# A change to a kernel

A Trainium2 kernel in raw Bass for eight cores. Each change is traced through the code before it is run; then its result is given, and at the end why.

## The inputs

From the reference program:

~~~python
kernel_name = 'mk_conv_preact_d2_conv_nhwc192_0cebe4'
~~~

The reference program's inputs, by name, type and shape, before any split over the cores:

~~~text
x: float32 [64, 56, 56, 192]
L0_conv_qkv_w: float32 [192, 576]
L0_conv_qkv_b: float32 [576]
L0_conv_proj_w: float32 [192, 192]
L0_conv_proj_b: float32 [192]
L0_conv_rel_table: float32 [169, 6]
L1_conv_w: float32 [3, 3, 1, 192]
L1_conv_b: float32 [192]
~~~

## The kernel

This version passes the check below. Parts that the changes do not touch are left out, as marked.

~~~python
import concourse.bass as bass
from concourse import mybir
from contextlib import ExitStack
CORES = 8
BATCH, HH, WW, CH = 64, 56, 56, 192
IMAGES = BATCH // CORES
WS, SHIFT, HEADS = 7, 3, 6
HD = CH // HEADS
STRIPS = HH // WS
WIN = WW // WS
L = WS * WS
TOK = WIN * L
PIX = HH * WW
ALL = IMAGES * STRIPS
MAIN = 128
TAIL = CH - MAIN
WP = 64
WN = 50
NX = 3
GROUP = CH // 32
EPS = 1e-5
LAG_STATS, LAG_NORM, LAG_SCORES, LAG_OUT, LAG_PROJ, LAG_CONV, LAG_TAIL = -11, -1, 1, 2, 3, 14, 14
UNITS = HEADS // 2
PAIRS = WIN // 2
XW = 60
MAIN_ROWS = 59
# ... lines 27 to 33 stand in the diff
SHARES = 4
RING = 4
SCALE = float(HD) ** -0.5
def swin_conv_kernel(nc, x, wqkv, vecs, bias, mask, gavg, convw, ident_d, y_main, y_tail):
# ... lines 38 to 40 left out
    with ctx:
        def sb(name, shape, dt=f32):
            return ctx.enter_context(nc.sbuf_tensor(name, shape, dt))
        def sem(name):
            return ctx.enter_context(nc.semaphore(name))
        XS = PIX
        Xm = sb("Xm", [128, NX * XS])
# ... lines 48 to 58 left out
        V = sb("V", [128, 3, PAIRS, CH])
# ... lines 60 to 63 left out
        P = sb("P", [128, 2, UNITS * WIN * 64])
# ... lines 65 to 67 left out
        ym = sb("ym", [128, 2, (MAIN_STEP + 1) * WW])
        yt = sb("yt", [128, 2, TAIL_STEP * WW])
# ... lines 70 to 72 left out
        NW = 3 * CH
# ... lines 74 to 79 left out
        zeros = sb("zeros", [128, 2 * MAIN_ROWS])
        BM = sb("BM", [128, 2, UNITS, TOK])
# ... lines 82 to 84 left out
        ident = sb("ident", [128, 128])
# ... lines 86 to 97 left out
        avg = sb("avg", [128, 2, 2, 2])
# ... lines 99 to 101 left out
        mfill = sb("mfill", [128, 2])
        ms = sb("ms", [128, 2])
        mw = sb("mw", [128, 2])
        weff = sb("weff", [128, 2, 2, 9])
        b2 = sb("b2", [128, 2, 2])
        def bank(name, n=1):
            return ctx.enter_context(nc.psum_tensor(name, [128, n, 512], f32))
        psS, psC, psO, psR = bank("psS", 3), bank("psC"), bank("psO", 2), bank("psR", 2)
# ... lines 110 to 118 left out
        w_low = sem("w_low")
        bias_parts = sem("bias_parts")
        bias_ready = sem("bias_ready")
# ... lines 122 to 129 stand in the diff
        x_stats = sem("x_stats")
        normed = sem("normed")
        high = sem("high")
# ... lines 133 to 135 left out
        qk_out = sem("qk_out")
        v_out = sem("v_out")
# ... lines 138 to 147 left out
        pt_out = sem("pt_out")
# ... lines 149 to 152 left out
        resid = sem("resid")
# ... lines 154 to 156 left out
        taken = [sem("taken1"), sem("taken2")]
        gn = [sem("gn1"), sem("gn2")]
        fixed = sem("fixed")
        conv_m = sem("conv_m")
        conv_start = sem("conv_start")
        prods = sem("prods")
        conv_p = sem("conv_p")
        stored = [sem("stored0"), sem("stored1")]
        stored_t = [sem("stored_t0"), sem("stored_t1")]
        GN, GATHER = [6, 11], [3, 4]
        FIX = 12
        def upto(per, strip, part, last=ALL - 1):
            if strip < 0:
                return 0
            if strip > last:
                strip, part = last, per
            return strip * per + part
# ... lines 174 to 179 left out
        def xtail(n, r, p0=None, p1=None):
            p = 0 if r < STRIPS // 2 else 64
            p0, p1 = (p, p + 64) if p0 is None else (p0, p1)
            return Xt[p0:p1, bass.ds((n % NX) * (XS // 2) + r % (STRIPS // 2) * TOK, TOK)]
        def grid(buf, p0, p1, base, rows, r0, nr, c0, ncol):
            v = buf[p0:p1, bass.ds(base, rows * XW)]
            return v.rearrange("p (r c) -> p r c", c=XW)[:, r0:r0 + nr, c0:c0 + ncol]
        def x1main(n, r0, nr, c0, ncol):
            return grid(x1m, 0, 128, (n % 2) * (MAIN_ROWS * XW), MAIN_ROWS, r0, nr, c0, ncol)
        def x1tail(n, p0, p1, r0, nr, c0, ncol):
            return grid(x1t, p0, p1, (n % 2) * (TAIL_ROWS * XW), TAIL_ROWS, r0, nr, c0, ncol)
        def attended(tl):
            p1, c0 = (128, 0) if tl == 0 else (64, TOK // 2)
            return psO[0:p1, :, c0:c0 + TOK // 2].rearrange("p w (a i) -> p a w i", i=L)
        def by_pair(v):
            return v.rearrange("p (a w i) -> p a w i", w=2, i=L)
        def stage(t_img, r, lag):
            k = r - lag
# ... lines 198 to 205 stand in the diff
            return min(TAIL_STEP, TAIL_ROWS - 2 - q * TAIL_STEP)
        def product(q, i):
            return prod[:, i % RING, 0:tail_rows(q) * WW]
# ... lines 209 to 232 stand in the diff
                    slot(n, r)
        vq, vk, vv, vpj, vcv = (vec[:, i:i + 2] for i in (0, 2, 4, 6, 8))
        block = ctx.enter_context(nc.Block())
        @block.sync
        def _(sp):
            half, quarter = PIX // 2, 4 * TOK
            sp.dma_start(Xm[:, 0:quarter], x[0, 0:128, 0:quarter]).then_inc(x_first[0], 16)
            for p0, c0 in ((0, 0), (64, half)):
                sp.dma_start(Xt[p0:p0 + 64, 0:half], x[0, 128:192, c0:c0 + half]).then_inc(x_first[1], 16)
            sp.dma_start(Xm[:, quarter:PIX], x[0, 0:128, quarter:PIX]).then_inc(x_first[2], 16)
            def slot(n, r):
                m = n + 2
                if r == 2 and 1 <= m < IMAGES:
                    if m == 1:
                        sp.wait_ge(consts, 16 * CONSTS)
                    else:
                        sp.wait_ge(x_loaded, 48 * (m - 1))
# ... lines 250 to 261 stand in the diff
                                 yt[:, q % 2, 0:tail_rows(q) * WW]).then_inc(stored_t[q % 2], 16)
            def load(m):
                sp.dma_start(Xm[:, bass.ds((m % NX) * XS, PIX)], x[m, 0:128, :]).then_inc(x_loaded, 16)
                half = PIX // 2
                for p0, c0 in ((0, 0), (64, half)):
# ... lines 267 to 281 stand in the diff
            def mixed(out, wc, rhs_m, rhs_t, w_first):
                terms = ((wm[:, wc], rhs_m), (wth[:, wc], rhs_t), (wtl[:, wc], rhs_t))
                for i, (w, v) in enumerate(terms):
                    a, b = (w, v) if w_first else (v, w)
                    last = mm(out, a, b, start=(i == 0), stop=(i == 2))
                return last
            def fold():
                pe.wait_ge(consts, 16 * CONSTS)
                for tl, c0 in ((0, NW), (1, NW + 128)):
                    mm(psC[:, 0, ST0 + tl:ST0 + tl + 1], wm[:, c0:c0 + 128], vv[:, 0:1], start=True, stop=False)
                    last = mm(psC[:, 0, ST0 + tl:ST0 + tl + 1], wf[0:64, c0:c0 + 128], vv[0:64, 1:2], start=False, stop=True)
                last.then_inc(folded, 1)
            pe.wait_ge(groups_loaded, 16)
            pe.wait_ge(psum_clear, 1)
            def score(r, w, hd):
                q, k = (qt, kt) if hd in (3, 4) else (qm, km)
                p = 32 * (3 if hd == 5 else hd % 3)
                p0, c0 = 64 * (hd // 3), w * L
                return mm(psS[p0:p0 + L, hd % 3, c0:c0 + L], q[p:p + 32, r % 2, c0:c0 + L],
                          k[p:p + 32, r % 2, c0:c0 + L], start=True, stop=True)
            def scores(n, r):
# ... lines 303 to 306 left out
                for w in range(WIN):
                    done = score(r, w, 2)
# ... lines 309 to 316 left out
                for w in range(2, WIN):
                    done = score(r, w, 3)
                    if w == WIN - 1:
                        done.then_inc(s_done, 1)
                    done = score(r, w, 4)
# ... lines 322 to 336 left out
            def attend(n, r, u):
# ... lines 338 to 342 left out
                for pair in range(PAIRS):
                    for top in range(2):
                        hd = u + 3 * top
                        o0, c0 = 32 * (hd % 4), (hd // 4) * (TOK // 2) + pair * L
                        for w in range(2):
                            last = mm(psO[o0:o0 + 32, w, c0:c0 + L], V[64 * w:64 * w + L, g % 3, pair, 32 * hd:32 * hd + 32],
# ... lines 349 to 366 left out
            def values(n, r, i):
                g = gidx(n, r)
                pe.wait_ge(qk_out, upto(4, g, 2 * i + 2))
                for pr in range(2):
                    p = 2 * i + pr
                    last = mixed(psR[:, place(n, r, 3 + i), pr * CH:pr * CH + CH], slice(2 * CH, 3 * CH),
                                 windows(xn[:, r % 2, :], p), windows(xts[:, r % 2, :], p), False)
                last.then_inc(v_done, 1)
            def project(n, r, tl):
                g = gidx(n, r)
# ... lines 377 to 379 left out
                c0 = NW + 128 * tl
                mixed(psO[:, tl, 0:TOK], slice(c0, c0 + 128), om[:, :], ots[:, :], True).then_inc(proj_done, 1)
            def averages(k, n, i, b):
                src = t2[:, k, :] if i else mv[:, k, :, 0]
                if i:
                    pe.wait_ge(gn[k], upto(GN[k], n, 3, IMAGES - 1))
                else:
                    pe.wait_ge(gathered[k], upto(GATHER[k], n, GATHER[k], IMAGES - 1))
                pe.wait_ge(v_out, upto(2, gidx(*b) - 1, 2))
# ... lines 389 to 398 stand in the diff
                e1, e2 = stage(n, r, LAG_PROJ + 1), stage(n, r, LAG_PROJ + 2)
                if (n, r) == (-1, STRIPS - 1):
                    fold()
# ... lines 402 to 407 left out
                if live(*s):
                    scores(*s)
                if live(*e):
                    project(*e, 0)
                    project(*e, 1)
                if live(*b):
# ... lines 414 to 423 stand in the diff
                    averages(0, a1[0], 0, b)
                if closes(*a2):
                    averages(0, a2[0], 1, b)
                if live(*b):
                    qk(*b, 2)
                if live(*o):
# ... lines 430 to 457 stand in the diff
            act.dma_start(G[:, :, :], gavg).then_inc(groups_loaded, 16)
            for dst, src in ((vec[:, :], vecs), (wm[:, :], wqkv[0:128, :]),
                             (wf[0:64, :], wqkv[128:192, :]), (wf[64:128, :], wqkv[128:192, :]),
                             (b0[0:64, :, :], bias[0:64, 0:UNITS, :]), (b0[64:128, :, :], bias[64:128, UNITS:HEADS, :]),
                             (mk[:, :, 0, :], mask[:, :, 0, :]), (mk[0:64, :, 1, :], mask[64:128, :, 1, :]),
                             (mk[64:128, :, 1, :], mask[64:128, :, 1, :]), (cw[:, :, :], convw),
                             (ident[:, :], ident_d)):
                act.dma_start(dst, src).then_inc(consts, 16)
            def split_weights():
                act.wait_ge(consts, 16 * CONSTS)
                A(wth[:, :], wf, ACT.Copy).then_inc(w_high, 1)
            def take_averages(k, n, i, b):
                if live(*b):
                    act.wait_ge(qk_done, upto(3, gidx(*b), 3))
# ... lines 472 to 478 stand in the diff
                    act.wait_ge(gn[0], upto(GN[0], n, GN[0], IMAGES - 1))
                    if n:
                        act.wait_ge(x_loaded, 48 * n)
                if tl == 0:
                    act.wait_ge(v_done, upto(2, g - 2, 2))
                    A(tok(xn[:, r % 2, :]), wt(xmain(n, r)), ACT.Identity, scale=rs[:, 0, n % 2, 0:1],
                      bias=nb1[:, n % 2, 0:1]).then_inc(normed, 1)
                    return
                act.wait_ge(low_t, upto(1, g - 2, 1))
                p0 = 0 if r < STRIPS // 2 else 64
                A(wt(nt[:, r % 2, :]), wt(xtail(n, r)), ACT.Identity, scale=rs[p0:p0 + 64, 0, n % 2, 1:2],
                  bias=nb1[p0:p0 + 64, n % 2, 1:2]).then_inc(normed, 1)
            def split(n, r):
                g = gidx(n, r)
                act.wait_ge(normed, upto(2, g, 2))
                act.wait_ge(v_done, upto(2, g - 2, 2))
                A(tok(xts[0:64, r % 2, :]), wt(nt[:, r % 2, :]), ACT.Copy).then_inc(high, 1)
            def win50(v):
                return v.rearrange("p (w t) -> p w t", t=WN)[:, :, 0:L]
            def evacuate_qk(n, r, j):
# ... lines 499 to 502 left out
                if j == 0:
                    A(wt(qm[:, r % 2, :]), win50(psR[:, place(n, r, j), 0:WIN * WN]), ACT.Identity, scale=SCALE,
                      bias=bq[:, 0:1]).then_inc(qk_out, 1)
                elif j == 1:
                    A(wt(km[:, r % 2, :]), win50(psR[:, place(n, r, j), 0:WIN * WN]), ACT.Identity, bias=vk[:, 0:1]).then_inc(qk_out, 1)
                else:
                    A(wt(qt[:, r % 2, :]), win50(psR[0:64, place(n, r, j), 0:WIN * WN]), ACT.Identity, scale=SCALE,
                      bias=bq[0:64, 1:2]).then_inc(qk_out, 1)
                    A(wt(kt[:, r % 2, :]), win50(psR[64:128, place(n, r, j), 0:WIN * WN]), ACT.Identity,
                      bias=vec[64:128, 3:4]).then_inc(qk_out, 1)
# ... lines 513 to 519 left out
            def exponentials(n, r, u):
                g = gidx(n, r)
                act.wait_ge(centred, upto(3, g, u + 1))
                dst = P[:, r % 2, u * WIN * 64:(u + 1) * WIN * 64].rearrange("p (w j) -> p w j", j=64)[:, :, 0:L]
                A(dst, sT[:, u, :].rearrange("p (w j) -> p w j", j=L), ACT.Exp).then_inc(exped, 1)
            def evacuate_pt(n, r):
# ... lines 526 to 528 left out
                src = psS[:, :, :].rearrange("p u (s i) -> p (u s) i", i=64)[:, :, 0:L]
                A(PT[:, :, :].rearrange("p u (s i) -> p (u s) i", i=L), src, ACT.Copy).then_inc(pt_out, 1)
            def evacuate_o(n, r, tl):
                g = gidx(n, r)
                if tl == 0:
                    act.wait_ge(av_done, upto(3, g, 3))
                    act.wait_ge(proj_done, upto(2, g - 1, 2))
                    A(by_pair(om[:, :]), attended(0), ACT.Copy).then_inc(o_high, 1)
                    return
                A(by_pair(ots[0:64, :]), attended(1), ACT.Copy).then_inc(o_high, 1)
            def first_tap(n, r):
                g = gidx(n, r)
                if r == 0:
                    act.wait_ge(fixed, FIX * (n + 1))
                act.wait_ge(conv_m, 8 * g)
# ... lines 544 to 558 stand in the diff
                    if 8 * g + i >= RING:
                        act.wait_ge(conv_p, 8 * g + i - RING + 1)
                    tap = TAPS[1 + i]
                    A(product(q, i).rearrange("p (a b) -> p a b", b=WW), shifted(tap),
                      ACT.Copy, scale=weff[:, n % 2, 1, tap:tap + 1]).then_inc(prods, 1)
            def slot(n, r):
                s, o, b, c = stage(n, r, LAG_SCORES), stage(n, r, LAG_OUT), (n, r), stage(n, r, LAG_TAIL)
                m, cm = stage(n, r, LAG_NORM), stage(n, r, LAG_CONV)
                a1, a2 = stage(n, r, LAG_STATS + 1), stage(n, r, LAG_STATS + 2)
                e1, e2 = stage(n, r, LAG_PROJ + 1), stage(n, r, LAG_PROJ + 2)
                if (n, r) == (-1, STRIPS - 2):
                    split_weights()
# ... lines 571 to 584 stand in the diff
                if live(*b):
                    evacuate_qk(*b, 0)
                if live(*s):
                    exponentials(*s, 0)
                if live(*o):
                    evacuate_pt(*o)
                if live(*b):
                    evacuate_qk(*b, 1)
# ... lines 593 to 598 stand in the diff
                    take_averages(1, e2[0], 1, b)
                if closes(*a1):
                    take_averages(0, a1[0], 0, b)
                if closes(*a2):
                    take_averages(0, a2[0], 1, b)
                if live(*b):
                    evacuate_qk(*b, 2)
                if tail:
                    products(*c, c[1] % 2 * 2 + 1)
                if live(*o):
                    evacuate_o(*o, 0)
                    evacuate_o(*o, 1)
# ... lines 611 to 625 stand in the diff
            for buf in (xn[:, :, :], xts[:, :, :].bitcast(f32)):
                spare = buf.rearrange("p b (w t) -> p (b w) t", t=WP)[:, :, L:WP]
                nc.gpsimd.memset(spare, 0.0)
            for b in range(2):
                nc.gpsimd.memset(x1main(b, 54, 1, 0, XW), 0.0)
                nc.gpsimd.memset(x1tail(b, 0, 128, 26, 5, 0, XW), 0.0)
# ... lines 632 to 634 left out
            def tables():
                pool.wait_ge(consts, 16 * CONSTS)
                for row in range(2):
                    for u in range(UNITS):
                        TT(BM[:, row, u, 0:TOK - L].rearrange("p (w j) -> p w j", j=L),
                           b0[:, u, :].unsqueeze(1).to_broadcast([128, WIN - 1, L]),
                           mk[:, row, 0, :].unsqueeze(1).to_broadcast([128, WIN - 1, L]), ALU.add)
                    last = TT(BM[:, row, :, TOK - L:TOK], b0[:, :, :],
                              mk[:, row, 1, :].unsqueeze(1).to_broadcast([128, UNITS, L]), ALU.add)
                last.then_inc(bias_table, 1)
                pool.wait_ge(w_low, 1)
                pool.wait_ge(folded, 1)
                for b in range(2):
                    last = nc.gpsimd.memset(P[:, b, :].rearrange("p (s j) -> p s j", j=64)[:, :, L:64], 0.0)
                last.then_inc(p_clear, 1)
            def per_window(v):
                return v.unsqueeze(2).to_broadcast([128, WIN, L])
            def centre(n, r, u):
# ... lines 653 to 655 left out
                TT(v, v, per_window(mx[:, u, :]), ALU.subtract).then_inc(centred, 1)
            def normalise(n, r, u):
                g = gidx(n, r)
                pool.wait_ge(recip, upto(1, g, 1))
                v = P[:, r % 2, u * WIN * 64:(u + 1) * WIN * 64].rearrange("p (w j) -> p w j", j=64)[:, :, 0:L]
                TT(v, v, per_window(rc[:, u, :]), ALU.mult).then_inc(probs, 1)
            def low_tail(n, r):
                g = gidx(n, r)
                if g == 1:
                    pool.wait_ge(p_clear, 1)
                pool.wait_ge(high, upto(1, g, 1))
# ... lines 667 to 673 stand in the diff
                    if i:
                        pool.wait_ge(conv_p, 8 * g + i)
                    TT(acc, acc, product(q, i), ALU.add).then_inc(conv_p, 1)
            def after(k, n, done):
                pool.wait_ge(gn[k], upto(GN[k], n, done, IMAGES - 1))
            def second_moments(k, n):
                pool.wait_ge(taken[k], upto(2, n, 1, IMAGES - 1))
                TT(dv[:, k, :], mv[:, k, :, 0], avg[:, k, 0, :], ALU.add).then_inc(gn[k], 1)
                after(k, n, 1)
                TT(t2[:, k, :], dv[:, k, :], dv[:, k, :], ALU.mult).then_inc(gn[k], 1)
                after(k, n, 2)
                TT(t2[:, k, :], t2[:, k, :], mv[:, k, :, 1], ALU.add).then_inc(gn[k], 1)
            def inverse_deviations(k, n):
                pool.wait_ge(pool_ready, 1)
                pool.wait_ge(taken[k], upto(2, n, 2, IMAGES - 1))
                if k == 0:
                    pool.wait_ge(normed, upto(2, gidx(n - 2, STRIPS - 1), 2))
                TT(gve[:, k, :], avg[:, k, 1, :], eps[:, :], ALU.add).then_inc(gn[k], 1)
                after(k, n, 4)
                TT(rs[:, k, n % 2, :], gve[:, k, :], half[:, :], ALU.pow).then_inc(gn[k], 1)
# ... lines 694 to 714 left out
            def rows(n, R, C, fill, fixes, copy):
# ... lines 716 to 728 left out
                copy(x1tail(n, 64, 128, 30, 1, 0, XW), x1tail(n, 0, 64, 1, 1, 0, XW)).then_inc(fixed, 1)
                fixes(12)
            def pads(n, part):
                copy = nc.gpsimd.tensor_copy
                def fill(dst, rows, cols, tl, p0=0):
                    z = zeros[p0:128, 0:rows * cols].rearrange("p (r c) -> p r c", c=cols)
                    v = mfill[p0:128, tl:tl + 1].unsqueeze(2).to_broadcast([128 - p0, rows, cols])
                    TT(dst, z, v, ALU.subtract).then_inc(fixed, 1)
                def fixes(done):
                    pool.wait_ge(fixed, upto(FIX, n, done, IMAGES - 1))
                R, C = MAIN_ROWS, TAIL_ROWS
                if part:
                    return rows(n, R, C, fill, fixes, copy)
                after(1, n, 11)
                pool.wait_ge(resid, upto(4, gidx(n, STRIPS - 1), 4))
                copy(x1main(n, 1, R - 2, 1, 3), x1main(n, 1, R - 2, 57, 3)).then_inc(fixed, 1)
                copy(x1tail(n, 0, 128, 1, C - 2, 1, 3), x1tail(n, 0, 128, 1, C - 2, 57, 3)).then_inc(fixed, 1)
                fixes(1)
                fill(x1main(n, 0, R, 0, XW)[:, :, 0:58:57], R, 2, 0)
# ... lines 748 to 768 stand in the diff
                    normalise(*s, 1)
                    normalise(*s, 2)
                if live(*m):
# ... lines 772 to 777 stand in the diff
                    second_moments(0, a1[0])
                if closes(*a2):
# ... lines 780 to 790 stand in the diff
            v_.memset(zeros[:, :], 0.0)
            v_.memset(psS[:, :, 0:WIN * L], 0.0).then_inc(psum_clear, 1)
            dve.wait_ge(psum_clear, 1)
            def setup():
                dve.wait_ge(pool_ready, 1)
                dve.wait_ge(w_high, 1)
                v_.tensor_tensor(wtl[:, :], wf, wth[:, :].bitcast(f32), ALU.subtract).then_inc(w_low, 1)
                v_.tensor_scalar(bq[:, :], vq, SCALE, None, ALU.mult).then_inc(bias_ready, 1)
                v_.reduce_sum(wsum[:, :], cw[:, :, :], AX.X).then_inc(bias_ready, 1)
            def setup_projection():
                dve.wait_ge(folded, 1)
                v_.tensor_tensor(bp[:, :], psC[:, 0, ST0:ST0 + 2], vpj, ALU.add).then_inc(bias_parts, 1)
                dve.wait_ge(bias_parts, 1)
                v_.tensor_tensor(bpc[:, :], bp[:, :], vcv, ALU.add).then_inc(bias_ready, 1)
# ... lines 805 to 834 left out
            def sums(n, r):
                g = gidx(n, r)
                dve.wait_ge(exped, upto(3, g, 3))
                src = P[:, r % 2, :].rearrange("p (s j) -> p s j", j=64)[:, :, 0:L]
# ... lines 839 to 876 left out
            def x1_statistics(n, r, tail):
# ... lines 878 to 880 left out
                r0 = WS * r
                pad = r == STRIPS - 1
                p0 = 0 if r < STRIPS // 2 else 64
                row = 1 + r0 - (HALF if p0 else 0)
# ... lines 885 to 906 left out
            def convolve(n, r, i):
                g = gidx(n, r)
                acc = psC[:, 0, 0:main_rows(r) * WW].rearrange("p (a b) -> p a b", b=WW)
                tap = TAPS[i]
                v = x1main(n, MAIN_STEP * r + tap // 3, main_rows(r), tap % 3, WW)
                out = acc
                if i == 1:
                    dve.wait_ge(conv_start, g + 1)
                else:
                    dve.wait_ge(conv_m, 8 * g + i - 1)
                if i == 8:
                    out = ym[:, r % 2, 0:main_rows(r) * WW].rearrange("p (a b) -> p a b", b=WW)
                    if g >= 2:
                        dve.wait_ge(stored[r % 2], 16 * (g // 2))
                v_.scalar_tensor_tensor(out=out, in0=v, scalar=weff[:, n % 2, 0, tap:tap + 1], in1=acc,
                                        op0=ALU.mult, op1=ALU.add).then_inc(conv_m, 1)
            def slot(n, r):
                s, o, e = stage(n, r, LAG_SCORES), stage(n, r, LAG_OUT), stage(n, r, LAG_PROJ)
                a, c = stage(n, r, LAG_STATS), stage(n, r, LAG_CONV)
                if (n, r) == (-1, STRIPS - 2):
# ... lines 927 to 940 stand in the diff
                    residual(*e, 1)
                if conv:
                    convolve(*c, 2)
                if live(*e):
                    x1_statistics(*e, 0)
                if conv:
                    convolve(*c, 3)
                if live(*e):
                    x1_statistics(*e, 1)
                if closes(*e):
                    norm_gather(1, e[0])
                if conv:
                    convolve(*c, 4)
# ... lines 954 to 959 left out
                if conv:
                    convolve(*c, 6)
                if live(*a) and a[0] != 1:
                    x_statistics(*a, 0)
                    x_statistics(*a, 1)
                if n == 0 and 1 <= r <= STRIPS // 2:
# ... lines 966 to 968 left out
                if conv:
                    convolve(*c, 7)
                if live(*o):
                    o_lows(*o)
                if conv:
# ... lines 974 to 985 stand in the diff
    import numpy as _np
    import concourse.bacc as _bacc
# ... lines 988 to 991 left out
    xw = _np.ascontiguousarray(xs.reshape(BATCH, STRIPS, WS, WIN, WS, CH).transpose(0, 5, 1, 3, 2, 4)
                               ).reshape(CORES, IMAGES, CH, PIX)
# ... lines 994 to 1010 left out
    bias = _np.zeros((128, HEADS, L), f)
# ... lines 1012 to 1015 left out
    for row in range(2):
# ... lines 1017 to 1027 left out
    ident = _np.eye(128, dtype=f)
# ... lines 1029 to 1039 left out
    ym = _np.concatenate([_np.asarray(core["out_0"]) for core in r.results]).reshape(BATCH, 128, 57, WW)
    yt = _np.concatenate([_np.asarray(core["out_1"]) for core in r.results]).reshape(BATCH, 2, TAIL, 29, WW)
    main = _np.concatenate([ym[:, :, 54:], ym[:, :, :53]], axis=2)
    tail = _np.concatenate([yt[:, 1, :, 26:], yt[:, 0, :, :28], yt[:, 1, :, :25]], axis=2)
    y = _np.concatenate([main, tail], axis=1).transpose(0, 2, 3, 1)
    return _np.ascontiguousarray(y)
~~~

## The check

Each version is built for the chip and then run in the instruction-level simulator with its race detector on. The run must end, and the outputs must be finite and agree with the reference within bounds. A version can fail by a data race, a semaphore race, a deadlock, NaN or inf, wrong values, a read of memory that it has not written, or a refusal by the build. The simulator fills memory that was never written with NaN and refuses most reads of bytes that still belong to an earlier tile.

## Change 1, to the kernel above

~~~diff
--- before.py
+++ after.py
@@ -27,7 +27,8 @@
 HALF = 28
 TAIL_ROWS = 31
 TAPS = (4, 0, 1, 2, 3, 5, 6, 7, 8)
-MAIN_DRAIN, TAIL_DRAIN = 6, 2
+EARLY_MAIN, EARLY_TAIL = 3, 1
+PIECES, LAST_TAIL = 4, 2
 CONSTS = 11
 MAIN_STEP, TAIL_STEP = WS, 8
 STEPS = STRIPS // 2
@@ -122,8 +123,10 @@
         folded = sem("folded")
         p_clear = sem("p_clear")
         bias_table = sem("bias_table")
-        diag_main = sem("diag_main")
-        diag_tail = sem("diag_tail")
+        diag_early = sem("diag_early")
+        diag_late = sem("diag_late")
+        edges_main = sem("edges_main")
+        edges_tail = sem("edges_tail")
         drain_conv = sem("drain_conv")
         drain_out = sem("drain_out")
         drain_stored = sem("drain_stored")
@@ -198,8 +201,10 @@
             return t_img + k // STRIPS, k % STRIPS
         def live(n, r):
             return 0 <= n < IMAGES
-        def streamed(n, r, until):
-            return live(n, r) and not (n == IMAGES - 1 and r >= until)
+        def main_streamed(n, r):
+            return 0 <= n < IMAGES - 1 and not (n == IMAGES - 2 and r >= EARLY_MAIN)
+        def tail_streamed(n, r):
+            return 0 <= n < IMAGES - 1 and not (n == IMAGES - 2 and r >= 2 * EARLY_TAIL)
         def main_rows(q):
             return MAIN_STEP + (q == STRIPS - 1)
         def tail_rows(q):
@@ -209,24 +214,36 @@
         def step(n, r):
             return n * STEPS + r // 2
         LAST_STEP = IMAGES * STEPS - 1
+        def made(n, r):
+            return step(n, r) - (STEPS - EARLY_TAIL if n == IMAGES - 1 else 0)
+        STRIPS_DONE = (IMAGES - 2) * STRIPS + EARLY_MAIN
         def closes(n, r):
             return r == STRIPS - 1 and live(n, r)
         def place(n, r, k):
             return (5 * gidx(n, r) + k) % 2
         def gidx(n, r):
             return n * STRIPS + r
-        def parts(first, end, banks):
-            return [(r, min(8, end - r), bank) for r, bank in zip(range(first, end, 8), banks)]
-        drain_main = parts(MAIN_DRAIN * MAIN_STEP, MAIN_ROWS - 2, [psS[:, 1, :], psS[:, 2, :], psR[:, 1, :]])
-        drain_tail = parts(TAIL_DRAIN * TAIL_STEP, TAIL_ROWS - 2, [psR[:, 0, :], psO[:, 0, :]])
-        drain_list = [(False, *d) for d in drain_main] + [(True, *d) for d in drain_tail]
-        diag_at, drain_at = (IMAGES - 3) % NX * XS, (IMAGES - 2) % NX * XS
-        def drain_y(k):
-            base = drain_at + sum(d[2] for d in drain_list[:k]) * WW
-            return Xm[:, base:base + drain_list[k][2] * WW]
-        def diagonal(is_tail, tap):
-            base = diag_at + (9 * is_tail + tap) * 128
+        EARLY = [(IMAGES - 2, False, MAIN_STEP * r, main_rows(r)) for r in range(EARLY_MAIN, STRIPS)]
+        EARLY += [(IMAGES - 2, True, TAIL_STEP * q, tail_rows(q)) for q in range(EARLY_TAIL, STEPS)]
+        EARLY = [EARLY[i] for i in (0, 1, 5, 2, 6, 7, 3, 4)]
+        LATE = [(IMAGES - 1, False, r0, min(8, MAIN_ROWS - 2 - r0)) for r0 in range(PIECES * MAIN_STEP, MAIN_ROWS - 2, 8)]
+        LATE += [(IMAGES - 1, True, TAIL_STEP * q, tail_rows(q)) for q in range(LAST_TAIL, STEPS)]
+        JOBS = EARLY + LATE
+        def job_bank(k):
+            return psR[:, k % 2, 0:JOBS[k][3] * WW]
+        def job_y(k):
+            img, is_tail, row, nrows = JOBS[k]
+            if img == IMAGES - 1:
+                base = (IMAGES - 1) % NX * XS + sum(j[3] for j in JOBS[len(EARLY):k]) * WW
+                return Xm[:, base:base + nrows * WW]
+            if is_tail:
+                return yt[:, row // TAIL_STEP % 2, 0:nrows * WW]
+            return ym[:, row // MAIN_STEP % 2, 0:nrows * WW]
+        def diagonal(img, is_tail, tap):
+            base = (img - 1) % NX * XS + (9 * is_tail + tap) * 128
             return Xm[:, base:base + 128]
+        def piece_bank(p):
+            return psC[:, 0, 0:MAIN_STEP * WW] if p == 0 else psS[:, p - 1, 0:MAIN_STEP * WW]
         def schedule(slot):
             for n in range(-2, IMAGES + 2):
                 for r in range(STRIPS):
@@ -250,12 +267,12 @@
                     sp.wait_ge(resid, upto(4, gidx(m - NX, STRIPS - 1), 4))
                     load(m)
                 cn, cr = stage(n, r, LAG_CONV)
-                if streamed(cn, cr, MAIN_DRAIN):
+                if main_streamed(cn, cr):
                     sp.wait_ge(conv_m, 8 * (gidx(cn, cr) + 1))
                     sp.dma_start(y_main[cn, :, cr * MAIN_STEP * WW:(cr * MAIN_STEP + main_rows(cr)) * WW],
                                  ym[:, cr % 2, 0:main_rows(cr) * WW]).then_inc(stored[cr % 2], 16)
                 cn, cr = stage(n, r, LAG_TAIL)
-                if cr % 2 and streamed(cn, cr, 2 * TAIL_DRAIN):
+                if cr % 2 and tail_streamed(cn, cr):
                     q = cr // 2
                     sp.wait_ge(conv_p, 8 * (step(cn, cr) + 1))
                     sp.dma_start(y_tail[cn, :, q * TAIL_STEP * WW:(q * TAIL_STEP + tail_rows(q)) * WW],
@@ -267,15 +284,36 @@
                     sp.dma_start(Xt[p0:p0 + 64, bass.ds((m % NX) * half, half)],
                                  x[m, 128:192, c0:c0 + half]).then_inc(x_loaded, 16)
             schedule(slot)
-            for k, (is_tail, row, rows, _) in enumerate(drain_list):
+            def store_job(k):
+                img, is_tail, row, nrows = JOBS[k]
                 sp.wait_ge(drain_out, k + 1)
-                dst = (y_tail if is_tail else y_main)[IMAGES - 1, :, row * WW:(row + rows) * WW]
-                sp.dma_start(dst, drain_y(k)).then_inc(drain_stored, 16)
+                dst = (y_tail if is_tail else y_main)[img, :, row * WW:(row + nrows) * WW]
+                if img == IMAGES - 1:
+                    done = drain_stored
+                else:
+                    done = stored_t[row // TAIL_STEP % 2] if is_tail else stored[row // MAIN_STEP % 2]
+                sp.dma_start(dst, job_y(k)).then_inc(done, 16)
+            def store_pieces(pair):
+                for p in (2 * pair, 2 * pair + 1):
+                    sp.wait_ge(conv_m, 8 * STRIPS_DONE + 16 * pair + 15 + p % 2)
+                    sp.dma_start(y_main[IMAGES - 1, :, p * MAIN_STEP * WW:(p + 1) * MAIN_STEP * WW],
+                                 ym[:, p % 2, 0:MAIN_STEP * WW]).then_inc(stored[p % 2], 16)
+            def store_step(q):
+                sp.wait_ge(conv_p, 8 * (made(IMAGES - 1, 2 * q) + 1))
+                sp.dma_start(y_tail[IMAGES - 1, :, q * TAIL_STEP * WW:(q * TAIL_STEP + tail_rows(q)) * WW],
+                             yt[:, q % 2, 0:tail_rows(q) * WW]).then_inc(stored_t[q % 2], 16)
+            for k in range(len(EARLY) + 2):
+                store_job(k)
+            store_pieces(0)
+            store_step(0)
+            for k in range(len(EARLY) + 2, len(JOBS)):
+                store_job(k)
+            store_pieces(1)
+            store_step(1)
             for b in range(2):
-                for sems, steps_done in ((stored, (IMAGES - 1) * STRIPS + MAIN_DRAIN),
-                                         (stored_t, (IMAGES - 1) * STEPS + TAIL_DRAIN)):
-                    sp.wait_ge(sems[b], 16 * len(range(b, steps_done, 2)))
-            sp.wait_ge(drain_stored, 16 * len(drain_list))
+                for sems, count in ((stored, (IMAGES - 1) * STRIPS + PIECES), (stored_t, (IMAGES - 1) * STEPS + LAST_TAIL)):
+                    sp.wait_ge(sems[b], 16 * len(range(b, count, 2)))
+            sp.wait_ge(drain_stored, 16 * len(LATE))
         @block.tensor
         def _(pe):
             mm = nc.tensor.matmul
@@ -389,10 +427,35 @@
                 pe.wait_ge(qk_out, upto(4, gidx(*b), 1))
                 for tl in range(2):
                     c0 = ST0 + 8 * k + 4 * i + tl
-                    p = psR[:, place(*b, 2), c0:c0 + 1]
+                    p = psR[:, place(*b, 2), c0:c0 + 1] if live(*b) else psO[:, 0, c0:c0 + 1]
                     mm(p, G[:, 0, 128 * tl:128 * tl + 128], src[:, 0:1], start=True, stop=False)
                     last = mm(p, G[:, 1, 128 * tl:128 * tl + 128], src[:, 1:2], start=False, stop=True)
                 last.then_inc(averaged[k], 1)
+            def convolve(k):
+                img, is_tail, row, nrows = JOBS[k]
+                if k == 0:
+                    pe.wait_ge(v_out, 2 * ALL)
+                    pe.wait_ge(qk_out, 4 * ALL)
+                    pe.wait_ge(fixed, FIX * (IMAGES - 1))
+                    pe.wait_ge(diag_early, 9)
+                if (img, is_tail) == (IMAGES - 2, True):
+                    pe.wait_ge(diag_early, 18)
+                if k == len(EARLY):
+                    pe.wait_ge(edges_main, 5)
+                if (img, is_tail) == (IMAGES - 1, True):
+                    pe.wait_ge(edges_tail, 7)
+                    pe.wait_ge(diag_late, 18)
+                if k >= 2:
+                    pe.wait_ge(drain_out, k - 1)
+                for i, tap in enumerate(TAPS):
+                    if k == len(EARLY):
+                        pe.wait_ge(diag_late, i + 1)
+                    if is_tail:
+                        v = x1tail(img, 0, 128, row + tap // 3, nrows, tap % 3, WW)
+                    else:
+                        v = x1main(img, row + tap // 3, nrows, tap % 3, WW)
+                    done = mm(job_bank(k), diagonal(img, is_tail, tap), v, start=(i == 0), stop=(i == 8))
+                done.then_inc(drain_conv, 1)
             def slot(n, r):
                 s, o, e, b = stage(n, r, LAG_SCORES), stage(n, r, LAG_OUT), stage(n, r, LAG_PROJ), (n, r)
                 a1, a2 = stage(n, r, LAG_STATS + 1), stage(n, r, LAG_STATS + 2)
@@ -414,10 +477,14 @@
                     qk(*b, 0)
                 if live(*o):
                     transpose_probs(*o)
+                if n == IMAGES and r < 3:
+                    convolve(2 * r)
                 if live(*b):
                     qk(*b, 1)
                 if closes(*e1):
                     averages(1, e1[0], 0, b)
+                if n == IMAGES and r == 3:
+                    convolve(5)
                 if closes(*e2):
                     averages(1, e2[0], 1, b)
                 if closes(*a1):
@@ -430,28 +497,14 @@
                     attend(*o, 0)
                     attend(*o, 1)
                     attend(*o, 2)
+                if n == IMAGES and r < 2:
+                    convolve(2 * r + 1)
                 if live(*b):
                     values(*b, 0)
                     values(*b, 1)
             schedule(slot)
-            last_image = IMAGES - 1
-            pe.wait_ge(fixed, FIX * IMAGES)
-            pe.wait_ge(v_out, 2 * ALL)
-            pe.wait_ge(pt_out, ALL)
-            pe.wait_ge(resid, 4 * ALL)
-            pe.wait_ge(taken[1], 2 * IMAGES)
-            for k, (is_tail, row, rows, out) in enumerate(drain_list):
-                if k == len(drain_main):
-                    pe.wait_ge(diag_tail, 9)
-                for i, tap in enumerate(TAPS):
-                    if k == 0:
-                        pe.wait_ge(diag_main, i + 1)
-                    if is_tail:
-                        v = x1tail(last_image, 0, 128, row + tap // 3, rows, tap % 3, WW)
-                    else:
-                        v = x1main(last_image, row + tap // 3, rows, tap % 3, WW)
-                    done = mm(out[:, 0:rows * WW], diagonal(is_tail, tap), v, start=(i == 0), stop=(i == 8))
-                done.then_inc(drain_conv, 1)
+            for k in range(6, len(JOBS)):
+                convolve(k)
         @block.scalar
         def _(act):
             A = nc.scalar.activation
@@ -472,7 +525,8 @@
                 act.wait_ge(averaged[k], upto(2, n, i + 1, IMAGES - 1))
                 act.wait_ge(gn[k], upto(GN[k], n - 1, GN[k], IMAGES - 1))
                 c0 = ST0 + 8 * k + 4 * i
-                A(avg[:, k, i, :], psR[:, place(*b, 2), c0:c0 + 2], ACT.Copy, scale=1.0 if i else -1.0).then_inc(taken[k], 1)
+                src = psR[:, place(*b, 2), c0:c0 + 2] if live(*b) else psO[:, 0, c0:c0 + 2]
+                A(avg[:, k, i, :], src, ACT.Copy, scale=1.0 if i else -1.0).then_inc(taken[k], 1)
             def normalise(n, r, tl):
                 g = gidx(n, r)
                 if r == 0 and tl == 0:
@@ -544,15 +598,27 @@
                 y = psC[:, 0, 0:main_rows(r) * WW].rearrange("p (a b) -> p a b", b=WW)
                 A(y, x1main(n, MAIN_STEP * r + TAPS[0] // 3, main_rows(r), TAPS[0] % 3, WW), ACT.Identity,
                   scale=weff[:, n % 2, 0, TAPS[0]:TAPS[0] + 1], bias=b2[:, n % 2, 0:1]).then_inc(conv_start, 1)
+            def first_tap_of_piece(p):
+                if p == 0:
+                    act.wait_ge(edges_main, 5)
+                    act.wait_ge(gn[1], GN[1] * IMAGES)
+                    act.wait_ge(conv_m, 8 * STRIPS_DONE)
+                    act.wait_ge(pt_out, ALL)
+                n = IMAGES - 1
+                y = piece_bank(p).rearrange("p (a b) -> p a b", b=WW)
+                A(y, x1main(n, MAIN_STEP * p + TAPS[0] // 3, MAIN_STEP, TAPS[0] % 3, WW), ACT.Identity,
+                  scale=weff[:, n % 2, 0, TAPS[0]:TAPS[0] + 1], bias=b2[:, n % 2, 0:1]).then_inc(conv_start, 1)
             def products(n, r, share):
-                q, g = r // 2, step(n, r)
+                q, g = r // 2, made(n, r)
                 def shifted(tap):
                     return x1tail(n, 0, 128, TAIL_STEP * q + tap // 3, tail_rows(q), tap % 3, WW)
-                if share == 0 and q == 0:
+                if share == 0 and q == 0 and n < IMAGES - 1:
                     act.wait_ge(fixed, FIX * (n + 1))
+                if share == 0 and q == 0 and n == IMAGES - 1:
+                    act.wait_ge(edges_tail, 7)
                 if share == 0:
                     if g >= 2:
-                        act.wait_ge(stored_t[q % 2], 16 * (g // 2))
+                        act.wait_ge(stored_t[q % 2], 16 * (step(n, r) // 2))
                     A(yt[:, q % 2, 0:tail_rows(q) * WW].rearrange("p (a b) -> p a b", b=WW), shifted(TAPS[0]),
                       ACT.Identity, scale=weff[:, n % 2, 1, TAPS[0]:TAPS[0] + 1], bias=b2[:, n % 2, 1:2]).then_inc(prods, 1)
                 for i in (2 * share, 2 * share + 1):
@@ -571,14 +637,14 @@
                 if (n, r) == (0, 0):
                     act.wait_ge(bias_ready, 3)
                     act.wait_ge(pool_ready, 1)
-                if c == (IMAGES - 1, 0):
-                    main_diagonals()
-                tail = streamed(*c, 2 * TAIL_DRAIN)
+                if n == IMAGES and r in (1, 2, 3):
+                    evict_job((1, 3, 4)[r - 1])
+                tail = tail_streamed(*c)
                 if live(*m):
                     normalise(*m, 0)
                     normalise(*m, 1)
                     split(*m)
-                if streamed(*cm, MAIN_DRAIN):
+                if main_streamed(*cm):
                     first_tap(*cm)
                 if tail:
                     products(*c, c[1] % 2 * 2 + 0)
@@ -593,6 +659,10 @@
                 if live(*s):
                     exponentials(*s, 1)
                     exponentials(*s, 2)
+                if n == IMAGES and r < 2:
+                    evict_job(2 * r)
+                if n == IMAGES and r == 4:
+                    evict_job(5)
                 if closes(*e1):
                     take_averages(1, e1[0], 0, b)
                 if closes(*e2):
@@ -611,15 +681,55 @@
                 if live(*b):
                     evacuate_v(*b, 0)
                     evacuate_v(*b, 1)
-            def main_diagonals():
-                act.wait_ge(gn[1], GN[1] * IMAGES)
-                for i, tap in enumerate(TAPS):
-                    A(diagonal(False, tap), ident[:, :], ACT.Copy, scale=weff[:, (IMAGES - 1) % 2, 0, tap:tap + 1]).then_inc(diag_main, 1)
+                if (n, r) == (IMAGES - 1, 6):
+                    diagonals(IMAGES - 2, False, 0, 4)
+                if (n, r) == (IMAGES - 1, 7):
+                    diagonals(IMAGES - 2, False, 4, 9)
+                if (n, r) == (IMAGES, 0):
+                    diagonals(IMAGES - 2, True, 0, 9)
+            def diagonals(img, is_tail, a0, a1):
+                sem_ = diag_late if img == IMAGES - 1 else diag_early
+                if a0 == 0:
+                    act.wait_ge(gn[1], GN[1] * (img + 1))
+                    act.wait_ge(resid, upto(4, gidx(img - 1, STRIPS - 1), 4))
+                for tap in TAPS[a0:a1]:
+                    A(diagonal(img, is_tail, tap), ident[:, :], ACT.Copy,
+                      scale=weff[:, img % 2, int(is_tail), tap:tap + 1]).then_inc(sem_, 1)
+            def evict_job(k):
+                img, is_tail, row, nrows = JOBS[k]
+                act.wait_ge(drain_conv, k + 1)
+                if img == IMAGES - 2 and is_tail:
+                    act.wait_ge(stored_t[row // TAIL_STEP % 2], 16 * (step(img, 2 * (row // TAIL_STEP)) // 2))
+                elif img == IMAGES - 2:
+                    act.wait_ge(stored[row // MAIN_STEP % 2], 16 * (gidx(img, row // MAIN_STEP) // 2))
+                else:
+                    act.wait_ge(resid, 4 * ALL)
+                A(job_y(k), job_bank(k), ACT.Identity,
+                  bias=b2[:, img % 2, int(is_tail):int(is_tail) + 1]).then_inc(drain_out, 1)
             schedule(slot)
-            for k, (is_tail, _, rows, out) in enumerate(drain_list):
-                act.wait_ge(drain_conv, k + 1)
-                A(drain_y(k), out[:, 0:rows * WW], ACT.Identity,
-                  bias=b2[:, (IMAGES - 1) % 2, int(is_tail):int(is_tail) + 1]).then_inc(drain_out, 1)
+            last = IMAGES - 1
+            first_tap_of_piece(0)
+            first_tap_of_piece(1)
+            evict_job(6)
+            diagonals(last, False, 0, 9)
+            evict_job(7)
+            products(last, 0, 0)
+            first_tap_of_piece(2)
+            first_tap_of_piece(3)
+            products(last, 0, 1)
+            evict_job(8)
+            diagonals(last, True, 0, 9)
+            products(last, 0, 2)
+            evict_job(9)
+            products(last, 0, 3)
+            evict_job(10)
+            products(last, 2, 0)
+            evict_job(11)
+            products(last, 2, 1)
+            evict_job(12)
+            products(last, 2, 2)
+            products(last, 2, 3)
+            evict_job(13)
         @block.gpsimd
         def _(pool):
             TT = nc.gpsimd.tensor_tensor
@@ -667,7 +777,7 @@
                 TT(tok(xts[64:128, r % 2, :]), wt(nt[:, r % 2, :]), tok(xts[0:64, r % 2, :].bitcast(f32)), ALU.subtract).then_inc(low_t, 1)
                 pool.wait_ge(low_t, upto(1, g, 1))
             def add_products(n, r, share):
-                q, g = r // 2, step(n, r)
+                q, g = r // 2, made(n, r)
                 acc = yt[:, q % 2, 0:tail_rows(q) * WW]
                 for i in (2 * share, 2 * share + 1):
                     pool.wait_ge(prods, 9 * g + i + 2)
@@ -748,21 +858,41 @@
                 fixes(2)
                 fill(x1tail(n, 0, 128, 0, C, 0, XW)[:, :, 0:58:57], C, 2, 1)
                 fixes(4)
+            def tail_columns():
+                n = IMAGES - 1
+                pool.wait_ge(resid, 4 * ALL)
+                nc.gpsimd.tensor_copy(x1tail(n, 0, 128, 1, TAIL_ROWS - 2, 1, 3),
+                                      x1tail(n, 0, 128, 1, TAIL_ROWS - 2, 57, 3)).then_inc(edges_tail, 1)
+            def tail_edges():
+                n, copy = IMAGES - 1, nc.gpsimd.tensor_copy
+                def fill(dst, p0, rows, cols):
+                    z = zeros[p0:128, 0:rows * cols].rearrange("p (r c) -> p r c", c=cols)
+                    v = mfill[p0:128, 1:2].unsqueeze(2).to_broadcast([128 - p0, rows, cols])
+                    TT(dst, z, v, ALU.subtract).then_inc(edges_tail, 1)
+                pool.wait_ge(edges_tail, 1)
+                fill(x1tail(n, 0, 128, 0, TAIL_ROWS, 0, XW)[:, :, 0:58:57], 0, TAIL_ROWS, 2)
+                pool.wait_ge(edges_tail, 2)
+                fill(x1tail(n, 64, 128, 26, 1, 0, XW), 64, 1, XW)
+                pool.wait_ge(edges_tail, 3)
+                copy(x1tail(n, 0, 64, 0, 1, 0, XW), x1tail(n, 64, 128, 29, 1, 0, XW)).then_inc(edges_tail, 1)
+                copy(x1tail(n, 0, 64, 29, 1, 0, XW), x1tail(n, 64, 128, 1, 1, 0, XW)).then_inc(edges_tail, 1)
+                copy(x1tail(n, 64, 128, 0, 1, 0, XW), x1tail(n, 0, 64, 28, 1, 0, XW)).then_inc(edges_tail, 1)
+                copy(x1tail(n, 64, 128, 30, 1, 0, XW), x1tail(n, 0, 64, 1, 1, 0, XW)).then_inc(edges_tail, 1)
             def slot(n, r):
                 s, m, c = stage(n, r, LAG_SCORES), stage(n, r, LAG_NORM), stage(n, r, LAG_TAIL)
                 a1, a2 = stage(n, r, LAG_STATS + 1), stage(n, r, LAG_STATS + 2)
                 e1, e2, e3 = (stage(n, r, LAG_PROJ + k) for k in (1, 2, 3))
                 c1 = stage(n, r, LAG_TAIL + 1)
-                tail = streamed(*c, 2 * TAIL_DRAIN)
+                tail = tail_streamed(*c)
                 if live(*s):
                     centre(*s, 0)
                     centre(*s, 1)
                     centre(*s, 2)
-                if streamed(*c1, 2 * TAIL_DRAIN):
+                if tail_streamed(*c1):
                     add_products(*c1, c1[1] % 2 * 2 + 1)
                 if tail:
                     add_products(*c, c[1] % 2 * 2 + 0)
-                if closes(*e3):
+                if closes(*e3) and e3[0] < IMAGES - 1:
                     pads(e3[0], 0)
                 if live(*s):
                     normalise(*s, 0)
@@ -772,6 +902,8 @@
                     if live(*s):
                         pool.wait_ge(probs, upto(3, gidx(*s), 3))
                     low_tail(*m)
+                if e1 == (IMAGES - 1, STRIPS - 1):
+                    tail_columns()
                 if closes(*e1):
                     second_moments(1, e1[0])
                 if closes(*a1):
@@ -780,11 +912,15 @@
                     input_norm(a2[0])
                 if closes(*e2):
                     conv_weights(e2[0])
-                if closes(*e3):
+                if closes(*e3) and e3[0] < IMAGES - 1:
                     pads(e3[0], 1)
                 if (n, r) == (-1, STRIPS - 1):
                     tables()
             schedule(slot)
+            tail_edges()
+            for q in range(LAST_TAIL):
+                for share in range(SHARES):
+                    add_products(IMAGES - 1, 2 * q, share)
         @block.vector
         def _(dve):
             v_ = nc.vector
@@ -927,14 +1063,12 @@
                     setup()
                 if (n, r) == (-1, STRIPS - 1):
                     setup_projection()
-                conv = streamed(*c, MAIN_DRAIN)
+                conv = main_streamed(*c)
                 if live(*s):
                     add_bias(*s)
                     maxima(*s)
                 if live(*e):
                     residual(*e, 0)
-                if c == (IMAGES - 1, 0):
-                    tail_diagonals()
                 if conv:
                     convolve(*c, 1)
                 if live(*e):
@@ -974,12 +1108,44 @@
                     convolve(*c, 8)
                 if closes(*a):
                     norm_gather(0, a[0])
-            def tail_diagonals():
-                dve.wait_ge(gn[1], GN[1] * IMAGES)
-                for tap in range(9):
-                    v_.tensor_scalar(diagonal(True, tap), ident[:, :], weff[:, (IMAGES - 1) % 2, 1, tap:tap + 1], None,
-                                     ALU.mult).then_inc(diag_tail, 1)
+            def main_edges():
+                n, copy = IMAGES - 1, v_.tensor_copy
+                def fill(dst, rows, cols):
+                    z = zeros[:, 0:rows * cols].rearrange("p (r c) -> p r c", c=cols)
+                    v = mfill[:, 0:1].unsqueeze(2).to_broadcast([128, rows, cols])
+                    v_.tensor_tensor(dst, z, v, ALU.subtract).then_inc(edges_main, 1)
+                dve.wait_ge(resid, 4 * ALL)
+                copy(x1main(n, 1, MAIN_ROWS - 2, 1, 3), x1main(n, 1, MAIN_ROWS - 2, 57, 3)).then_inc(edges_main, 1)
+                dve.wait_ge(gn[1], GN[1] * (IMAGES - 1) + 6)
+                dve.wait_ge(edges_main, 1)
+                fill(x1main(n, 0, MAIN_ROWS, 0, XW)[:, :, 0:58:57], MAIN_ROWS, 2)
+                dve.wait_ge(edges_main, 2)
+                fill(x1main(n, 54, 1, 0, XW), 1, XW)
+                dve.wait_ge(edges_main, 3)
+                copy(x1main(n, 0, 1, 0, XW), x1main(n, MAIN_ROWS - 2, 1, 0, XW)).then_inc(edges_main, 1)
+                copy(x1main(n, MAIN_ROWS - 1, 1, 0, XW), x1main(n, 1, 1, 0, XW)).then_inc(edges_main, 1)
+            def convolve_pair(pair):
+                n, base = IMAGES - 1, 8 * STRIPS_DONE + 16 * pair
+                for i in range(1, 9):
+                    for p in (2 * pair, 2 * pair + 1):
+                        k = 2 * (i - 1) + p % 2
+                        acc = piece_bank(p).rearrange("p (a b) -> p a b", b=WW)
+                        out = acc
+                        if i == 1:
+                            dve.wait_ge(conv_start, STRIPS_DONE + p + 1)
+                        else:
+                            dve.wait_ge(conv_m, base + k - 1)
+                        if i == 8:
+                            out = ym[:, p % 2, 0:MAIN_STEP * WW].rearrange("p (a b) -> p a b", b=WW)
+                            dve.wait_ge(stored[p % 2], 16 * ((gidx(n, 0) + p) // 2))
+                        tap = TAPS[i]
+                        v_.scalar_tensor_tensor(out=out, in0=x1main(n, MAIN_STEP * p + tap // 3, MAIN_STEP, tap % 3, WW),
+                                                scalar=weff[:, n % 2, 0, tap:tap + 1], in1=acc,
+                                                op0=ALU.mult, op1=ALU.add).then_inc(conv_m, 1)
             schedule(slot)
+            main_edges()
+            for pair in range(PIECES // 2):
+                convolve_pair(pair)
 _SHAPES = [(IMAGES, 128, MAIN_ROWS * WW - 2 * WW), (IMAGES, 128, (TAIL_ROWS - 2) * WW)]
 def kernel(x, L0_conv_qkv_w, L0_conv_qkv_b, L0_conv_proj_w, L0_conv_proj_b, L0_conv_rel_table,
            L1_conv_w, L1_conv_b):
~~~

### Trace

1. The diff, in order.
- Constants: EARLY_MAIN 3, EARLY_TAIL 1, PIECES 4, LAST_TAIL 2.
- Semaphores: diag_early, diag_late, edges_main and edges_tail replace two.
- Helpers: two streamed predicates, `made`, JOBS, `job_bank` (psR), `job_y` (ym, yt, Xm), `diagonal` (Xm), `piece_bank` (psC, psS).
- Sync: store_job, store_pieces, store_step.
- Tensor: averages go to psO when b is not live; `convolve(k)` sits inside the slots.
- Scalar: piece first taps, `diagonals`, `evict_job`, and a closing list.
- GpSimd: tail_columns, tail_edges, last add_products.
- Vector: main_edges, convolve_pair.

2. Job list. EARLY reordered is main3, main4, tail1, main5, tail2, tail3, main6, main7. LATE is main rows 28, 36, 44, 52 (8, 8, 8, 5 rows) and tail q2, q3 (8, 5 rows). That gives 14 jobs. The widest output is 8*56 = 448 columns, inside one 512-column bank. LATE outputs take 42*56 = 2352 of 3136 columns in Xm. Eighteen diagonals take 2304. Sizes fit.

3. Does each image get all its rows? Image 6 streams main strips 0-2 at slots (7,6), (7,7), (8,0), and tail q0 at (7,6), (7,7); its jobs cover strips 3-7 and q1-3. Image 7 has pieces 0-3 (rows 0-27), jobs 28-56, tail steps q0, q1, and jobs q2, q3. Nothing is missing or doubled.

4. Xm reuse. Image 6 diagonals use slot (6-1)%3 = 2, held by image 5, gated by `resid` of image 5. Image 7 diagonals use slot 0 (image 6), gated likewise. LATE outputs use slot 1 under `act.wait_ge(resid, 4 * ALL)`. No load with m >= 8 exists, so nothing refills these slots.

5. psR. convolve(0) waits `v_out, 2 * ALL` and `qk_out, 4 * ALL`, so the evacuations have read both banks. From k=2, `drain_out, k - 1` means that job k-2, same bank, has been evicted. The scalar engine evicts 0; 1, 2; 3; 4; 5 in slots (8,0)-(8,4), then 6..13, so the counts match job numbers. PSUM reader and writer never meet in a bank.

6. Could the interleaving hang? Slot (8,0): evict 0 follows evacuate_pt and all exponentials, and PE runs convolve(0) before attend, needing diag_early 9 (4+5 from (7,6), (7,7)) beside its waits on `v_out`, `qk_out` and `fixed`. evict 1 at (8,1) waits stored[0] >= 16*26: strip 2 is convolved by Vector at (8,0). Sync's earlier wait, conv_p 8*25, is met by GpSimd's add_products at (8,0). convolve(2) waits diag_early 18, issued at the end of scalar (8,0). convolve(3) needs drain_out 2, evict 1. evict 3 needs stored[1] 16*26, which includes store_job(0); Sync is already past its schedule waits. No cycle appears.

7. Store counts for jobs. main3: 51//2 = 25 odd strips, the last being 6/1. main6: 54//2 = 27, including job 1. main7: 27, including job 3. tail1: 25//2 = 12. tail2: 13, including step 24. tail3: 13, including job 2. Each eviction waits for the preceding DMA of its semaphore before another is issued, so two DMAs in flight cannot jointly satisfy a wait. drain_stored is awaited only at its full total.

8. Pieces. STRIPS_DONE = 51. conv_start waits are 52..55. In pair 0, op k waits 408+k-1, so op k-2, the same accumulator, is complete. Last ops are k=14, 15; Sync waits 408+15 and 408+16. The ym waits are 16*28, 28, 29, 29. Pair 1 needs pieces 0 and 1 stored, which Sync issues after job 9. evict 9 does not depend on Vector pair 1: neither the scalar engine up to it nor convolve(9) waits for a `conv_m` of pair 1, and first_tap_of_piece(2) and (3) write psS banks 1 and 2, untouched by pair 0. This terminates. Final counts are range(0,60,2) = 30, and 15 for each tail semaphore.

9. Are psC and psS free? Piece 0 waits conv_m 408, so Vector has left psC; pt_out ALL comes after the last use of psS. Four pieces have four banks, and Vector and Scalar use one bank in sequence through conv_start. The Trainium skill's PSUM page says that even two readers in the same bank and quadrant collide; no such pair exists here.

10. Tail counts. made(7,0) = 28-3 = 25, made(7,2) = 26, following 25 streamed steps. prods waits 9*25+i+2, conv_p waits 8*25+i, store_step(0) 8*26: consistent. yt waits use step()//2 = 14, covering jobs 4 and 5. GpSimd reaches tail_edges without needing products, so `edges_tail, 7` is met.

11. psO averages. Image 0, k=0 falls at (-1,5), (-1,6), before attention; ACT chooses the same place. Image 7, k=1 falls at (8,3), (8,4). `gathered[1]` follows Vector's last residual and statistics, so the psO readers are finished. The second average waits gn[1], which follows the first take. Closed.

12. Edges. Twelve fixes split into main 1+2+2 = 5 and tail 1+2+4 = 7, agreeing with FIX. Is the write of column 57 after its read? Main: edges_main 1 precedes the fill, row fill follows 2, row copies follow 3. Tail: waits 1, 2, 3 likewise, including cross-partition GpSimd reads, for which the Trainium skill requires a semaphore wait. zeros holds 118 columns and 59*2 = 118. Early tail_columns writes columns 1-3 from 57-59 after all residuals; the columns that the statistics read are in omitted lines.

13. Is mfill ready? main_edges waits gn[1] >= 77+6, where pads waited 11. Increments 1-3 are moments, 4 and 5 the deviation and its power. The sixth and its neighbours are in the omitted lines 694-714, so whether mfill is written by then is not shown. tail_edges reads mfill on its writer's engine after conv_weights, whose internal waits are also omitted. fill stores 0 - mfill, and avg[0] holds the negated mean, so a sixth step that forms mfill from avg[0] would fit; this is not proved.

14. Overwriting of image 6 data. x1, weff and b2 slot 0 have no later writer, since image 7 uses slot 1. Diagonals and biases wait gn[1] 77 or 88. PE reads of image 6 wait `fixed` 84, produced at (7,5).

15. No fault is shown by the printed lines. The riskiest new access is Vector's fill from mfill, held by `dve.wait_ge(gn[1], GN[1] * (IMAGES - 1) + 6)`; if the sixth increment were too early, a race would come first. The forecast is a pass.

Verdict before the run: it passes the check (chance of passing: 80 in 100).

### Result

The version passed the check.

## Why change 1 passed

A near version deadlocked:

~~~text
DeadlockException: Deadlock detected!
simulate(): machine quiescent with 10 timeline(s) still parked — deadlock:
  Core 0: DVE waits for ACT, ACT waits for DVE.
  Core 0: DVE is stuck at I-18467 (TensorTensor, kernel.py:986): o_high (Sem143) is 124 and must be >= 126. ACT I-13561 (Activation, kernel.py:590) would add 1, but comes 3 instructions after I-13557, where ACT is stuck; 3 more instructions would add to it.
  Core 0: ACT is stuck at I-13557 (EventSemaphore, just before kernel.py:709): conv_m (Sem157) is 407 and must be >= 408. DVE I-18470 (TensorScalarPtr, kernel.py:1059) would add 1, but comes 2 instructions after I-18467, where DVE is stuck; 32 more instructions would add to it.
[cut]
~~~

From that version to this one:

~~~diff
--- before.py
+++ after.py
@@ -226,5 +226,5 @@
         EARLY = [(IMAGES - 2, False, MAIN_STEP * r, main_rows(r)) for r in range(EARLY_MAIN, STRIPS)]
         EARLY += [(IMAGES - 2, True, TAIL_STEP * q, tail_rows(q)) for q in range(EARLY_TAIL, STEPS)]
-        EARLY = EARLY[:5] + [EARLY[7], EARLY[5], EARLY[6]]
+        EARLY = [EARLY[i] for i in (0, 1, 5, 2, 6, 7, 3, 4)]
         LATE = [(IMAGES - 1, False, r0, min(8, MAIN_ROWS - 2 - r0)) for r0 in range(PIECES * MAIN_STEP, MAIN_ROWS - 2, 8)]
         LATE += [(IMAGES - 1, True, TAIL_STEP * q, tail_rows(q)) for q in range(LAST_TAIL, STEPS)]
@@ -700,8 +700,6 @@
                 act.wait_ge(drain_conv, k + 1)
                 if img == IMAGES - 2 and is_tail:
-                    act.wait_ge(conv_p, 8 * (made(img, 0) + EARLY_TAIL))
                     act.wait_ge(stored_t[row // TAIL_STEP % 2], 16 * (step(img, 2 * (row // TAIL_STEP)) // 2))
                 elif img == IMAGES - 2:
-                    act.wait_ge(conv_m, 8 * STRIPS_DONE)
                     act.wait_ge(stored[row // MAIN_STEP % 2], 16 * (gidx(img, row // MAIN_STEP) // 2))
                 else:
~~~

The tightest place is `evict_job(0)` in slot (8,0). ACT runs it before `evacuate_o`. Vector, in the same slot, runs `o_lows(*o)` before `convolve(*c, 8)` of image 6, strip 2, the increment that brings `conv_m` to 8*51 = 408.

The near version had `act.wait_ge(conv_m, 8 * STRIPS_DONE)` in the eviction. Its message shows the cycle: ACT stuck at `conv_m` 407 of 408, DVE at `o_high` 124 of 126, with 126 coming from ACT instructions behind that wait.

The passing version keeps `act.wait_ge(stored[row // MAIN_STEP % 2], ...)`. Job 0 is strip 51, so it needs `stored[1]` at 16*25, the odd strips up to 49, convolved at (7,7). Job 1 needs `stored[0]` at 16*26, which includes strip 50, but runs at (8,1), after `evacuate_o`. So each half of `ym` stays guarded without the broad wait.

The old order would likely have hung next (not run): job 5 was tail3, needing `stored_t[1]` at 16*13. Streamed odd steps give 12, and the thirteenth is tail1, then job 6, evicted later. Now tail1 is job 2 and tail3 job 5.

The deciding rule is from the code and message: an in-order engine must not wait for an increment whose producer needs that engine's later work.

The trace in hindsight. The forecast was right. Steps 6 and 7 decided it: 51//2 = 25 for job 0, `stored[0]` at 16*26 only at (8,1), and tail3's thirteenth store coming from job 2.



Step 6 does not test the edge that broke the near version, `o_lows` waiting on `o_high` from an `evacuate_o` placed behind `evict_job(0)`. It also does not name job 0's stored wait there; step 7 supplies the count.

Step 13 rests on the omitted lines for `mfill`, and step 12 leaves open the columns the statistics read. The pass settles both for the simulator's race detector, not for the chip.

To carry over. When evictions are interleaved into a running schedule, check for each new wait whether its last increment sits behind a wait on something this engine issues later in the same slot. For a double-buffered output, also check that the job order supplies the previous store of the same parity first.
